# A change to a kernel

A Trainium2 kernel in raw Bass. Each change is traced through the code before it is run; then its result is given, and at the end why.

## The inputs

From the reference program:

~~~python
kernel_name = 'mk_decoder_preln_d1_seqx_r8_14d6cb'
~~~

The reference program's inputs, by name, type and shape:

~~~text
x: float32 [8, 128, 256]
ctx_2048: float32 [8, 128, 256]
L0_attn_W_dq: float32 [256, 128]
L0_attn_W_uq: float32 [128, 224]
L0_attn_W_qr: float32 [128, 32]
L0_attn_W_dkv: float32 [256, 170]
L0_attn_W_ukv: float32 [170, 480]
L0_attn_W_kr: float32 [256, 32]
L0_attn_W_o: float32 [256, 256]
L0_attn_q_ln_w: float32 [128]
L0_attn_q_ln_b: float32 [128]
L0_attn_kv_ln_w: float32 [170]
L0_attn_kv_ln_b: float32 [170]
L0_xattn_Wh: float32 [2, 128, 128]
L0_xattn_wg_w: float32 [256, 256]
L0_xattn_wo_w: float32 [256, 256]
L0_xattn_gn_gamma: float32 [256]
L0_xattn_gn_beta: float32 [256]
L0_ffn_gate_w: float32 [16, 256]
L0_ffn_w_gate_up: float32 [16, 256, 352]
L0_ffn_w_down: float32 [16, 176, 256]
L0_ffn_shared_gate_up: float32 [256, 704]
L0_ffn_shared_down: float32 [352, 256]
~~~

## The kernel

This version passes the check below. Parts that the changes do not touch are left out, as marked.

~~~python
import numpy as np
import concourse.bass as bass
from concourse import mybir
from contextlib import ExitStack
T = 128
B = 8
D = 256
KD = D // 128
H, DH = 16, 16
HN = 14
NOPE = HN * DH
ROPE = (H - HN) * DH
# ... lines 13 to 17 left out
CH = 4
NC = H // CH
# ... lines 20 to 22 left out
I = 176
# ... lines 24 to 30 left out
RB = 4
PAIRS = B // 2
EARLY = 6
C_ID, C_ROPE, C_HEAD, C_DECAY = 0, 128, 128 + 4 * DH, 128 + 4 * DH + 8
C_IOTA = C_DECAY + XH * T
C_N = C_IOTA + E
R_THR, R_LOW, R_BLK, R_SLOT, R_TOK, R_DUMMY = (int(v) for v in np.cumsum([0, B, E * E, BLOCKS, T, 2 * B]))
R_N = R_DUMMY + BLOCKS
def constants():
    c = np.zeros((128, C_N), np.float32)
    p = np.arange(128)
    c[:, C_ID:C_ID + 128] = np.eye(128)
    freqs = (1.0 / 10000.0 ** (np.arange(0, DH, 2, dtype=np.float32) / DH)).astype(np.float32)
# ... lines 44 to 50 stand in the diff
        decay = decay / np.sqrt(decay.sum(-1))[None, :] / np.sqrt(float(HD))
        c[:, C_DECAY + h * T:C_DECAY + (h + 1) * T] = decay.T
    c[:, C_IOTA:C_IOTA + E] = np.arange(E)
    return c
def routing_constants():
    c = np.zeros((128, R_N), np.float32)
    p = np.arange(128)[:, None]
    c[:, R_THR:R_THR + B] = 128.0 * np.arange(B)
    c[:, R_LOW:R_LOW + E * E] = (np.arange(E)[None, :] < np.arange(E)[:, None]).reshape(1, -1)
    c[:, R_BLK:R_BLK + BLOCKS] = np.arange(BLOCKS)
    c[:, R_SLOT:R_SLOT + T] = np.arange(T)
    c[:, R_TOK:R_TOK + B] = T * np.arange(B)
    c[:, R_TOK + B:R_TOK + 2 * B] = p + 1
    c[:, R_DUMMY:R_DUMMY + BLOCKS] = DUMMY + T * np.arange(BLOCKS) + p + 1
    return c
def bf16_constants():
    p = np.arange(128)
    c = np.concatenate([np.where(p[None, :] <= p[:, None], 0.0, MASKED), p[:, None] < p[None, :]], 1)
    return c.astype(mybir.dt.np(mybir.dt.bfloat16))
def decoder_layer(nc, x, ctx_in, table, table_b, table_r, w_m, w_q, w_kv, w_out, ln_q, ln_kv, wh, wg, wo, gn,
                  gate, w_gu, w_dn, s_gu_d, s_dn_d, out):
    f32, bf16, i32 = mybir.dt.float32, mybir.dt.bfloat16, mybir.dt.int32
    ALU, ACT, AX = mybir.AluOpType, mybir.ActivationFunctionType, mybir.AxisListType
    ctx = ExitStack()
    with ctx:
        def sb(name, shape, dt=f32):
            return ctx.enter_context(nc.sbuf_tensor(name, shape, dt))
# ... lines 78 to 81 left out
        tab = sb("tab", [128, C_N])
        wm_s = sb("wm_s", [128, KD, MW])
        idf = tab[:, C_ID:C_ID + 128]
        tabr = wm_s[:].rearrange("p k n -> p (k n)")[:, 0:R_N]
        tabb = sb("tabb", [128, 2 * 128], bf16)
        maskb, trib = (tabb[:, i * 128:(i + 1) * 128] for i in range(2))
# ... lines 88 to 91 left out
        wout_s = sb("wout_s", [128, KD, D])
        lnq_s = sb("lnq_s", [128, 2])
        lnkv_s = sb("lnkv_s", [KPH, 2, 2])
        wh_s = sb("wh_s", [128, XH, HD])
        wg_s = sb("wg_s", [128, KD, D])
        wo_s = sb("wo_s", [128, KD, D])
        gn_s = sb("gn_s", [128, KD, 2])
        gate_s = sb("gate_s", [128, KD, E])
        gu_s = sb("gu_s", [128, KD, E, 2 * I])
        dn_s = sb("dn_s", [IH, 2, E, D])
        sgu_s = sb("sgu_s", [128, KD, 2 * SI])
        x_s = sb("x_s", [128, B, D])
        x1_s = sb("x1_s", [128, B, D])
# ... lines 105 to 111 stand in the diff
        cqT = sb("cqT", [128, 2, T])
        ckvT = sb("ckvT", [KPH, 2, 2, T])
        qk = sb("qk", [128, 2, 2 * D])
# ... lines 115 to 122 stand in the diff
        o_s = sb("o_s", [128, 2, D])
        oT = sb("oT", [128, 2, KD, T])
        xb = sb("xb", [128, 2, D])
        bxT = sb("bxT", [128, 2, KD, T])
        cs = qx_s[:].rearrange("p b k t -> p (b k t)")[:, 0:B * D].rearrange("p (b d) -> p b d", b=B)
        cT = pr_s[:].rearrange("p r h t -> p (r h t)").rearrange("p (h j t) -> p h j t", h=XH, j=4)
        st = sb("st", [128, 2, 6])
        ag = sb("ag", [128, 2, 2, 2])
        ve = sb("ve", [128, 2, 2, 1])
        rs = sb("rs", [128, 2, 2, 1])
        agp = sb("agp", [128, 2, 2, 2, 2])
        vep = sb("vep", [128, 2, 2, 2])
        rsp = sb("rsp", [128, 2, 2, 2])
# ... lines 136 to 140 left out
        bank = [ctx.enter_context(nc.psum_tensor(f"bank{i}", [128, 512], f32)) for i in range(8)]
# ... lines 142 to 151 left out
        (pe_x_T, pe_latents, pe_latents_T, pe_keys_values, pe_queries, pe_qk_T, pe_scores, pe_probs_T,
         pe_weighed, pe_attn_T, pe_attn_out, pe_x1_T, pe_cross_queries, pe_cross_scores) = [sem(n) for n in (
            "pe_x_T pe_latents pe_latents_T pe_keys_values pe_queries pe_qk_T pe_scores pe_probs_T pe_weighed "
            "pe_attn_T pe_attn_out pe_x1_T pe_cross_queries pe_cross_scores").split()]
        pe_gates, act_gates = sem("pe_gates"), sem("act_gates")
        pe_ctx_T, pe_ctx_keys, pe_ctx_values = sem("pe_ctx_T"), sem("pe_ctx_keys"), sem("pe_ctx_values")
        chain = sem("chain")
        (dve_x_var, dve_x_normed, dve_queries, dve_masked, dve_row_max, dve_x1, dve_x1_var,
         dve_x1_normed, dve_latents_var, dve_latents_normed, dve_attn_normed) = [sem(n) for n in (
            "dve_x_var dve_x_normed dve_queries dve_masked dve_row_max dve_x1 dve_x1_var dve_x1_normed "
            "dve_latents_var dve_latents_normed dve_attn_normed").split()]
        (act_exp, act_keys_values, act_attn_T, act_x_T, act_qk_T, act_probs_T, act_x1_T,
         act_cross_queries, act_latents, act_ctx_T, act_ctx_keys, act_ctx_values) = [sem(n) for n in (
            "act_exp act_keys_values act_attn_T act_x_T act_qk_T act_probs_T act_x1_T act_cross_queries "
            "act_latents act_ctx_T act_ctx_keys act_ctx_values").split()]
        (pool_x_rstd, pool_latents_rstd, pool_x1_rstd, pool_keys_spread) = [sem(n) for n in (
            "pool_x_rstd pool_latents_rstd pool_x1_rstd pool_keys_spread").split()]
# ... lines 169 to 181 left out
        dma_gathered = [sem(f"dma_gathered{i}") for i in range(RB)]
        dma_scattered = [sem(f"dma_scattered{i}") for i in range(RB)]
# ... lines 184 to 189 left out
        def carve(t, cols):
            flat, at = t
            t[1] = at + cols
            return flat[:, at:at + cols]
        scr = [sc_s[:].rearrange("p r h t -> p (r h t)"), 0]
        prr = [pr_s[:].rearrange("p r h t -> p (r h t)"), 0]
        ptr = [prT[:].rearrange("p r h t -> p (r h t)"), 0]
        qtr = [qkT[:].rearrange("p r h t -> p (r h t)"), 0]
        qkr = [qk[:].rearrange("p r t -> p (r t)"), 0]
        aT = carve(scr, XH * T).rearrange("p (h t) -> p h t", h=XH)
        atmp = carve(scr, XH * T).rearrange("p (h t) -> p h t", h=XH)
# ... lines 201 to 207 left out
        lg = carve(qtr, B * E).rearrange("p (t e) -> p t e", t=B)
        ex = carve(qtr, B * E).rearrange("p (t e) -> p t e", t=B)
        prob = carve(qtr, B * E).rearrange("p (t e) -> p t e", t=B)
        s8 = sb("s8", [128, 8, B])
        oh = carve(qtr, 2 * B * E).rearrange("p (k t e) -> p k t e", k=2, t=B)
        t128 = carve(qtr, 2 * B * E).rearrange("p (k t e) -> p k t e", k=2, t=B)
        ohp = carve(qkr, 2 * B * E).rearrange("p (k t e) -> p k t e", k=2, t=B)
        mb = sb("mb", [128, B, E], bf16)
        cmp = carve(qkr, E * E).rearrange("p (a b) -> p a b", a=E)
        nb = sb("nb", [128, 3, E])
        posi = sb("posi", [128, 3, 2 * B], i32)
        posf = sb("posf", [128, 3, 2 * B])
        bcmp = carve(qkr, BLOCKS * E)[0:1, :].rearrange("p (a b) -> p a b", a=BLOCKS)
        be = sb("be", [1, 2, BLOCKS])
        bei = sb("bei", [1, BLOCKS], i32)
        shared_bank = [(6, 7), (3, 1)]
# ... lines 224 to 232 stand in the diff
        num_b = carve(qxr, 2 * B * BLOCKS).bitcast(bf16).rearrange("p (f n b) -> p f n b", f=2, n=2 * B)
        bx = carve(qxr, RB * D).rearrange("p (r n) -> p r n", r=RB)
        yg = [half.rearrange("p (r k d) -> p r k d", r=B // 2, k=2) for half in
              (cv_s[:].rearrange("p b h e -> p (b h e)"), gu_s[:].rearrange("p k e n -> p (k e n)")[:, 0:B * D])]
        yg = [yg[t // (B // 2)][:, t % (B // 2)] for t in range(B)]
        bs = carve(prr, 2 * I).rearrange("p (r n) -> p r n", r=2)
        bh = carve(prr, 2 * I).rearrange("p (r n) -> p r n", r=2)
        bhT = carve(ptr, 4 * T)[0:IH, :].rearrange("p (r k t) -> p r k t", r=2, k=2)
        idx = ptr[0][:, ptr[1]:].bitcast(i32)[:, 0:2 * BLOCKS].rearrange("p (k b) -> p k b", k=2)
        ids = ptr[0][:, ptr[1] + 64:ptr[1] + 64 + 4 * BLOCKS].rearrange("p (k b) -> p k b", k=4)
        def xpart(b):
            return [i for i, (lo, hi) in enumerate(XPARTS) if lo <= b < hi][0]
        block = ctx.enter_context(nc.Block())
        @block.sync
        def _(sp):
            xv = x.rearrange("b p d -> p b d")
            cv = ctx_in.rearrange("b p d -> p b d")
            sp.dma_start(x_s[:, 0:1, :], xv[:, 0:1, :]).then_inc(ld_x[0], 16)
            sp.dma_start(tab[:, C_ID:C_ID + 128], table[:, C_ID:C_ID + 128]).then_inc(ld_identity, 16)
            sp.dma_start(wm_s[:], w_m.rearrange("(k p) n -> p k n", p=128)).then_inc(ld_w_m, 16)
            sp.dma_start(cs[:, 0:4, :], cv[:, 0:4, :]).then_inc(ld_ctx0, 16)
            sp.dma_start(wh_s[:], wh.rearrange("h p n -> p h n")).then_inc(ld_wh, 16)
            sp.dma_start(tab[:, C_ROPE:], table[:, C_ROPE:]).then_inc(ld_table, 16)
            sp.dma_start(x_s[:, 1:3, :], xv[:, 1:3, :]).then_inc(ld_x[1], 16)
            sp.dma_start(wq_s[:], w_q).then_inc(ld_w_q, 16)
            sp.dma_start(tabb[:], table_b).then_inc(ld_table_b, 16)
            sp.dma_start(wkv_s[:], w_kv.rearrange("(k p) n -> p k n", p=KPH)).then_inc(ld_w_kv, 16)
            sp.dma_start(lnq_s[:], ln_q).then_inc(ld_ln, 16)
            sp.dma_start(lnkv_s[:], ln_kv.rearrange("(k p) n -> p k n", p=KPH)).then_inc(ld_ln, 16)
            sp.dma_start(x_s[:, 3:8, :], xv[:, 3:8, :]).then_inc(ld_x[2], 16)
            sp.dma_start(cs[:, 4:8, :], cv[:, 4:8, :]).then_inc(ld_ctx1, 16)
            sp.dma_start(wout_s[:], w_out.rearrange("(k p) n -> p k n", p=128)).then_inc(ld_w_out, 16)
            sp.dma_start(wg_s[:], wg.rearrange("(k p) n -> p k n", p=128)).then_inc(ld_wg_wo, 16)
            sp.dma_start(wo_s[:], wo.rearrange("(k p) n -> p k n", p=128)).then_inc(ld_wg_wo, 16)
            sp.dma_start(gn_s[:], gn.rearrange("(k p) n -> p k n", p=128)).then_inc(ld_wg_wo, 16)
            sp.dma_start(gate_s[:], gate.rearrange("(k p) n -> p k n", p=128)).then_inc(ld_gate, 16)
            sp.dma_start(sgu_s[:], s_gu_d.rearrange("(k p) n -> p k n", p=128)).then_inc(ld_shared, 16)
            for k in range(KD):
                for e in range(0, E, 4):
                    sp.dma_start(gu_s[:, k, e:e + 4, :],
                                 w_gu[e:e + 4, k * 128:(k + 1) * 128, :].rearrange("e p n -> p e n")).then_inc(ld_gate_up, 16)
            for k in range(2):
                for e in range(0, E, 8):
                    sp.dma_start(dn_s[:, k, e:e + 8, :],
# ... lines 277 to 283 stand in the diff
                sp.wait_ge(dve_ffn_in, q + 1)
                sp.dma_start(ffn_in[2 * q * T:2 * (q + 1) * T, :].rearrange("(b p) d -> p b d", b=2),
                             x1_s[:, 2 * q:2 * q + 2, :]).then_inc(dma_ffn_in, 16)
            for r in range(RB):
                sp.wait_ge(dma_scattered[r], 16 * len(range(r, BLOCKS, RB)))
            for t in range(B):
                sp.dma_start(yg[t],
                             expert_out[0:SLOTS, :].rearrange("(k b p) d -> b p k d", k=2, b=B)[t]).then_inc(dma_token_outputs[t], 16)
            sp.wait_ge(dma_out, 16 * B)
        @block.gpsimd
        def _(pool):
            nc.gpsimd.memset(halfpow[:], -0.5).then_inc(set_pool, 1)
            nc.gpsimd.memset(v_s[:, :, :, DH:DH + 1], 1.0).then_inc(set_pool, 1)
            pool.wait_ge(set_pool, 2)
            def rsqrt(kind, b, ready, done):
                pool.wait_ge(ready, b + 1)
                nc.gpsimd.tensor_tensor(rs[:, kind, b % 2, :], ve[:, kind, b % 2, :], halfpow[:, 0:1],
                                        ALU.pow).then_inc(done, 1)
            def rsqrt_latent(b):
                pool.wait_ge(dve_latents_var, b + 1)
                nc.gpsimd.tensor_tensor(rs2[:, b % 2, :], ve2[:, b % 2, :], halfpow[:], ALU.pow).then_inc(pool_latents_rstd, 1)
            def expand(b, g):
                pool.wait_ge(act_qk_T, b + 1)
                if b >= 2:
# ... lines 308 to 315 stand in the diff
            for i in range(-2, B + 2):
                if tiles(i - 2):
                    rsqrt(LX1, i - 2, dve_x1_var, pool_x1_rstd)
                if tiles(i + 2):
                    rsqrt_latent(i + 2)
                if tiles(i + 1):
                    expand(i + 1, 0)
                if 0 < i + 3 < B:
                    rsqrt(LX, i + 3, dve_x_var, pool_x_rstd)
                if tiles(i + 1):
                    expand(i + 1, 1)
            def rsqrt_pair(kind, q, ready, done):
                pool.wait_ge(ready, q + 1)
                nc.gpsimd.tensor_tensor(rsp[:, kind, q % 2, :], vep[:, kind, q % 2, :], halfpow[:], ALU.pow).then_inc(done, 1)
            def gate_mix(q):
# ... lines 331 to 334 left out
                nc.gpsimd.tensor_tensor(zT[q % 2][:], qx_s[:, 2 * q:2 * q + 2, 0:KD, :].rearrange("p b k t -> p k b t"),
                                        yT[q % 2][:], ALU.mult).then_inc(pool_gated, 1)
# ... lines 337 to 349 left out
            for f in range(2):
                last = nc.gpsimd.tensor_tensor(
                    num_b[:, f].rearrange("p (k t) b -> p k t b", k=2), num.rearrange("p (k t) b -> p k t b", k=2),
                    tabr[:, R_TOK + f * B:R_TOK + (f + 1) * B].unsqueeze(1).unsqueeze(3).to_broadcast([128, 2, B, BLOCKS]),
                    ALU.mult)
            last.then_inc(pool_block_numbers, 1)
            LAG = RB + 3
            pool.wait_ge(dma_ffn_in, 16 * PAIRS)
            pool.wait_ge(dve_rows, 1)
            for i in range(BLOCKS + LAG):
                if i < BLOCKS:
                    if i >= RB:
                        pool.wait_ge(pe_block_T, i - RB + 1)
                    pool.indirect_dma_start(bx[:, i % RB, :], None, ffn_in[:],
                                            bass.IndirectOffsetOnAxis(ap=idx[:, 0, i:i + 1], axis=0)).then_inc(dma_gathered[i % RB], 16)
                k = i - LAG
                if k >= 0:
                    pool.wait_ge(dve_expert_out, k + 1)
                    pool.indirect_dma_start(expert_out[:], bass.IndirectOffsetOnAxis(ap=idx[:, 1, k:k + 1], axis=0),
                                            by[:, k % RB, :], None).then_inc(dma_scattered[k % RB], 16)
        @block.tensor
        def _(pe):
            mm, tr = nc.tensor.matmul, nc.tensor.transpose
# ... lines 373 to 379 left out
            def front_project(b):
# ... lines 381 to 383 left out
                for k in range(KD):
                    last = mm(bank[4][:, 0:MW], xT[:, b % 2, k, :], wm_s[:, k, :], start=k == 0, stop=k == KD - 1)
# ... lines 386 to 393 left out
            def keys_values(b):
                pe.wait_ge(act_latents, b + 1)
                if b >= 3:
                    pe.wait_ge(act_attn_T, b - 2)
                for k in range(2):
                    last = mm(bank[3][:, 0:NOPE + D], ckvT[:, b % 2, k, :], wkv_s[:, k, :], start=k == 0, stop=k == 1)
                last.then_inc(pe_keys_values, 1)
                mm(bank[4][:, 0:QW], cqT[:, b % 2, :], wq_s[:], start=True, stop=True).then_inc(pe_queries, 1)
            def qk_transpose(b):
                pe.wait_ge(dve_queries, b + 1)
                pe.wait_ge(act_keys_values, b + 1)
                pe.wait_ge(act_x_T, min(b + 2, B))
# ... lines 406 to 423 stand in the diff
                    pe.wait_ge(act_probs_T, n)
                for h in range(CH):
                    last = tr(bank[2][:, h * T:(h + 1) * T], pr_s[:, n % 2, h, :], idf)
                last.then_inc(pe_probs_T, 1)
            def weigh_values(n):
                b, c = n // NC, n % NC
                pe.wait_ge(act_probs_T, n + 1)
                if c == 0 and b >= 1:
                    pe.wait_ge(dve_attn_normed, b)
                for h in range(CH):
                    hh = c * CH + h
                    last = mm(bank[6][:, hh * (DH + 1):(hh + 1) * (DH + 1)], prT[:, n % 2, h, :],
                              v_s[:, b % 3, hh, :], start=True, stop=True)
                last.then_inc(pe_weighed, 1)
            def out_bank(b):
                return bank[3] if b < B - 1 else bank[0]
            def out_transpose(b):
# ... lines 441 to 443 left out
                if b == B - 1:
                    pe.wait_ge(dve_masked, NC * B)
# ... lines 446 to 448 left out
            def out_project(b):
                pe.wait_ge(act_attn_T, b + 1)
                pe.wait_ge(act_keys_values, min(b + 4, B))
                for k in range(KD):
                    last = mm(out_bank(b)[:, 0:D], oT[:, b % 2, k, :], wout_s[:, k, :], start=k == 0, stop=k == KD - 1)
# ... lines 454 to 459 left out
            def cross_queries(b):
                pe.wait_ge(act_x1_T, b + 1)
                pe.wait_ge(act_qk_T, min(b + 4, B))
                if b == B - 1:
                    pe.wait_ge(dve_masked, NC * B)
                for h in range(XH):
                    last = mm(bank[5 if b < B - 1 else 1][:, h * T:(h + 1) * T], wh_s[:, h, :], qx_s[:, b, XH + h, :],
                              start=True, stop=True)
                last.then_inc(pe_cross_queries, 1)
            def cross_scores(b):
                pe.wait_ge(act_cross_queries, b + 1)
                for h in range(XH):
                    last = mm(bank[7][:, h * T:(h + 1) * T], ck_s[:, h, b, :], qx_s[:, b, h, :],
                              start=b == 0 and h == 0, stop=b == B - 1, skip_group_check=True)
                last.then_inc(pe_cross_scores, 1)
            def ctx_part(g, step):
# ... lines 476 to 481 left out
                if step == 1:
                    pe.wait_ge(ld_wh, 16)
                    for h in range(XH):
                        pe.wait_ge(act_ctx_T, XH * g + h + 1)
                        if g:
                            pe.wait_ge(act_ctx_values, 2)
                        mm(bank[h][:], wh_s[:, h, :], cT[:, h, :, :], start=True, stop=True).then_inc(pe_ctx_keys, 1)
                if step == 2:
                    pe.wait_ge(act_ctx_keys, XH * (g + 1))
                    for j in range(4):
                        for h in range(XH):
                            last = mm(bank[1 + j // 2][:, (j % 2) * D + h * HD:(j % 2) * D + (h + 1) * HD],
# ... lines 494 to 496 left out
            def gates(q, m):
                if q < 2 and m == 0:
                    pe.wait_ge(act_gates, 1) if q else pe.wait_ge(dve_queries, B)
                if q == 3 and m == 0:
                    pe.wait_ge(act_cross_queries, B - 1)
                for k in range(KD):
                    last = mm(bank[gate_bank[q]][:, 2 * m * T:2 * (m + 1) * T], wg_s[:, k, m * 128:(m + 1) * 128],
                              qx_s[:, 2 * q:2 * q + 2, XH + k, :], start=k == 0, stop=k == KD - 1)
                if m == KD - 1:
                    last.then_inc(pe_gates, 1)
            def cross_residual(q):
                if q == 0:
                    pe.wait_ge(act_x1_T, B - 1)
                if q >= 2:
                    pe.wait_ge(act_x2, q - 1)
                mm(bank[cross_bank[q % 2]][:], idf, x1_s[:, 2 * q:2 * q + 2, :].rearrange("p b d -> p (b d)"),
# ... lines 513 to 520 stand in the diff
                    weigh_values(n - 3)
            pe.wait_ge(ld_identity, 16)
            front_transpose(0)
            pe.wait_ge(ld_w_m, 16)
            front_project(0)
            ctx_part(0, 0)
            ctx_part(0, 1)
            latent_transpose(0)
            ctx_part(0, 2)
            pe.wait_ge(ld_w_q, 16)
            pe.wait_ge(ld_w_kv, 16)
            front_transpose(1)
            keys_values(0)
            ctx_part(1, 0)
            front_project(1)
            qk_transpose(0)
            ctx_part(1, 1)
            latent_transpose(1)
# ... lines 539 to 560 stand in the diff
                if tiles(i - 2):
                    cross_transpose(i - 2)
                if tiles(i - 3):
                    cross_scores(i - 3)
                if i == B - 2:
                    gates(0, 0)
                attention(NC * i + 3)
                if i == B - 2:
                    gates(0, 1)
                if i == B - 1:
                    gates(1, 0)
                if tiles(i - 1):
                    out_transpose(i - 1)
# ... lines 574 to 578 left out
            attention(NC * B)
            attention(NC * B + 1)
            attention(NC * B + 2)
# ... lines 582 to 595 left out
            def cross_mix(q):
                pe.wait_ge(dve_decayed, 1)
                o = bank[mix_bank[q]][:].rearrange("p (b h e) -> p b h e", b=2, h=XH)
                for h in range(XH):
                    last = mm(o[:, :, h, :], aT[:, h, :], cv_s[:, 2 * q:2 * q + 2, h, :],
# ... lines 601 to 610 left out
            def cross_out(q):
                pe.wait_ge(pool_gated, q + 1)
                for b in range(2):
                    for k in range(KD):
                        last = mm(bank[cross_bank[q % 2]][:, b * D:(b + 1) * D], zT[q % 2][:, k, b, :], wo_s[:, k, :],
# ... lines 616 to 626 left out
            def router(q):
                pe.wait_ge(act_ffn_in_T, q + 1)
                for b in (2 * q, 2 * q + 1):
                    for k in range(KD):
                        last = mm(bank[5][:, b * E:(b + 1) * E], xfT[:, k, b, :], gate_s[:, k, :],
                                  start=k == 0, stop=k == KD - 1)
                last.then_inc(pe_logits, 1)
            def shared_gate(b):
                pe.wait_ge(act_ffn_in_T, b // 2 + 1)
                pe.wait_ge(dve_shared_hidden, b - 1) if b >= 2 else pe.wait_ge(act_x2, (b + 1) * PAIRS // 2)
                for k in range(KD):
                    last = mm(bank[shared_bank[b % 2][0]][:, 0:SI], xfT[:, k, b, :], sgu_s[:, k, 0:SI],
                              start=k == 0, stop=k == KD - 1)
                last.then_inc(pe_shared_gate, 1)
            def shared_up(b):
                for k in range(KD):
                    last = mm(bank[shared_bank[b % 2][1]][:, 0:SI], xfT[:, k, b, :], sgu_s[:, k, SI:2 * SI],
# ... lines 644 to 652 left out
            def shared_down(b):
# ... lines 654 to 656 left out
                for k in range(3):
                    r = min(128, SI - k * 128)
                    last = mm(bank[0][:, 0:D], shT[0:r, b % 2, k, :], sdn_s[0:r, k, :], start=k == 0, stop=k == 2)
                last.then_inc(pe_shared_down, 1)
            def count_pairs():
# ... lines 662 to 664 left out
                for t in range(B - 1):
                    mm(rank[:, (t + 1) * E:].rearrange("p (t e) -> p t e", e=E), onesb[:],
                       mb[:, t:t + 1, :].to_broadcast([128, B - 1 - t, E]), start=t == 0, stop=False,
                       skip_group_check=True)
                mm(rank, trib, mb[:].rearrange("p t e -> p (t e)"), start=False, stop=True, skip_group_check=True)
                for t in range(B):
                    last = mm(bank[2][:, B * E:(B + 1) * E], onesb[:], mb[:, t, :], start=t == 0, stop=t == B - 1)
                last.then_inc(pe_counts, 1)
            def slot_table():
                pe.wait_ge(dve_slot_hot, 1)
                pe.wait_ge(pool_block_numbers, 1)
                for k in range(2):
                    for t in range(B):
                        for f in range(2):
                            last = mm(bank[5][:, k * BLOCKS:(k + 1) * BLOCKS], hot[:, k * B + t, :],
# ... lines 680 to 695 left out
            def expert_up(i, par, e):
# ... lines 697 to 699 left out
                for k in range(KD):
                    last = mm(bank[2 + par][:, 0:2 * I], bxT[:, par, k, :], gu_s[:, k, bass.ds(e, 1), :],
                              start=k == 0, stop=k == KD - 1)
                last.then_inc(pe_expert_up, 1)
            def expert_down(i, par, e):
                pe.wait_ge(act_hidden_T, i + 1)
                for k in range(2):
                    last = mm(bank[4 + par][:, 0:D], bhT[:, par, k, :], dn_s[:, k, bass.ds(e, 1), :],
                              start=k == 0, stop=k == 1)
                last.then_inc(pe_expert_down, 1)
            expert_reg = [pe.alloc_register(f"expert{j}") for j in range(RB)]
# ... lines 711 to 714 left out
            def step(i, j, nth):
                par = j % 2
                block_transpose((j + 3) % RB, nth + (j + 3) // RB, i + 1)
                expert_up(i, par, expert((j + 2) % RB))
                read_expert(i + 1, (j + 3) % RB)
                hidden_transpose(i - 1, 1 - par)
                expert_down(i - 2, par, expert(j % RB))
# ... lines 722 to 773 left out
            FULL = (BLOCKS - 3) // RB
            with pe.Fori(0, FULL) as nth:
                for j in range(RB):
                    step(nth * RB + (j + 2), j, nth)
            for i in range(RB * FULL + 2, BLOCKS - 1):
                step(i, i - 2 - RB * FULL, FULL)
            i = BLOCKS - 1
            expert_up(i, i % 2, expert(i % RB))
            hidden_transpose(i - 1, 1 - i % 2)
            expert_down(i - 2, i % 2, expert((i - 2) % RB))
            hidden_transpose(i, i % 2)
            expert_down(i - 1, 1 - i % 2, expert((i - 1) % RB))
            pe.wait_ge(dve_expert_out, i - 1)
            expert_down(i, i % 2, expert(i % RB))
# ... lines 788 to 790 left out
                if b + 1 < B:
                    shared_gate(b + 1)
                pe.wait_ge(dve_expert_out, BLOCKS)
                shared_transpose(b)
                if b + 1 < B:
                    shared_up(b + 1)
                shared_down(b)
        @block.scalar
        def _(act):
            copy = lambda o, i: nc.scalar.activation(o, i, ACT.Copy)
            def exps(n):
                act.wait_ge(dve_row_max, n + 1)
# ... lines 803 to 810 stand in the diff
                if b >= 2:
                    act.wait_ge(pe_qk_T, b - 1)
                if b >= 3:
                    act.wait_ge(pe_weighed, NC * (b - 2))
                copy(qk[:, b % 2, D:D + NOPE], bank[3][:, 0:NOPE])
                copy(v_s[:, b % 3, :, 0:DH], bank[3][:, NOPE:NOPE + D].rearrange("p (h d) -> p h d", h=H)).then_inc(act_keys_values, 1)
            def ot_out(b):
                act.wait_ge(pe_attn_T, b + 1)
                if b >= 2:
                    act.wait_ge(pe_attn_out, b - 1)
                copy(oT[:, b % 2, :, :].rearrange("p k t -> p (k t)"), bank[3 if b < B - 1 else 0][:, 0:D]).then_inc(act_attn_T, 1)
            def xT_out(b):
# ... lines 823 to 826 left out
            def qkT_out(b):
                act.wait_ge(pe_qk_T, b + 1)
                if b >= 2:
                    act.wait_ge(pe_scores, NC * (b - 1))
                    act.wait_ge(pool_keys_spread, 2 * (b - 1))
                copy(qkT[:, b % 2, :, :].rearrange("p k t -> p (k t)"), bank[5][:, 0:4 * T]).then_inc(act_qk_T, 1)
            def prT_out(n):
                act.wait_ge(pe_probs_T, n + 1)
                if n >= 2:
                    act.wait_ge(pe_weighed, n - 1)
# ... lines 837 to 850 left out
            def latents_out(b):
# ... lines 852 to 854 left out
                nc.scalar.activation(cqT[:, b % 2, :], bank[4][:, 0:T], ACT.Identity, scale=lnq_s[:, 0:1], bias=lnq_s[:, 1:2])
                for k in range(2):
                    last = nc.scalar.activation(ckvT[:, b % 2, k, :], bank[4][0:KPH, (k + 1) * T:(k + 2) * T],
                                                ACT.Identity, scale=lnkv_s[:, k, 0:1], bias=lnkv_s[:, k, 1:2])
                last.then_inc(act_latents, 1)
            def ctx_out(g, step):
# ... lines 861 to 870 left out
                if step == 2:
                    for j in range(2):
                        act.wait_ge(pe_ctx_values, 2 * g + j + 1)
                        copy(cv_s[:, 4 * g + 2 * j:4 * g + 2 * j + 2, :, :].rearrange("p j h t -> p (j h t)"),
                             bank[1 + j][:]).then_inc(act_ctx_values, 1)
            tiles = lambda b: 0 <= b < B
            def attention(n):
                if 0 <= n - 2 < NC * B:
                    prT_out(n - 2)
                if 0 <= n < NC * B:
# ... lines 881 to 894 left out
            for i in range(B):
                attention(NC * i)
# ... lines 897 to 900 left out
                attention(NC * i + 1)
                attention(NC * i + 2)
# ... lines 903 to 906 left out
                if i >= 0:
                    prT_out(NC * i + 1)
# ... lines 909 to 912 left out
                exps(NC * i + 3)
# ... lines 914 to 917 left out
            attention(NC * B)
            attention(NC * B + 1)
# ... lines 920 to 927 left out
            def yT_out(q):
# ... lines 929 to 931 left out
                for k in range(KD):
                    last = nc.scalar.activation(yT[q % 2][:, k, :, :].rearrange("p b t -> p (b t)"),
                                                bank[2][:, 2 * k * T:2 * (k + 1) * T],
                                                ACT.Identity, scale=gn_s[:, k, 0:1], bias=gn_s[:, k, 1:2])
# ... lines 936 to 947 left out
            def shT_out(b):
# ... lines 949 to 951 left out
                copy(shT[:, b % 2, 0:2, :].rearrange("p k t -> p (k t)"), bank[4][:, 0:2 * T])
                copy(shT[0:SI - 256, b % 2, 2, :], bank[4][0:SI - 256, 2 * T:3 * T]).then_inc(act_shared_T, 1)
# ... lines 954 to 967 left out
            nc.scalar.activation(ex, lg, ACT.Exp).then_inc(act_router_exp, 1)
# ... lines 969 to 1005 left out
        def _(dve):
# ... lines 1007 to 1011 left out
                dve.wait_ge(chain, count[0])
            def variance(kind, b, src, eps, done):
                link(V.bn_stats(st[:, 0, :], src))
                link(V.bn_aggr(ag[:, kind, b % 2, :], st[:, 0, :]))
                V.tensor_scalar_add(ve[:, kind, b % 2, :], ag[:, kind, b % 2, 1:2], eps).then_inc(done, 1)
            def normalize(kind, b, o, src):
                return V.tensor_scalar(o, src, ag[:, kind, b % 2, 0:1], rs[:, kind, b % 2, :], ALU.subtract, ALU.mult)
            def x_variance(b):
                dve.wait_ge(ld_x[xpart(b)], 16)
                variance(LX, b, x_s[:, b, :], LN_EPS, dve_x_var)
            def x_normalize(b):
                dve.wait_ge(pool_x_rstd, b + 1)
# ... lines 1024 to 1038 stand in the diff
                V.tensor_tensor(dst, t[:, 0:ROPE], t[:, ROPE:2 * ROPE], ALU.add).then_inc(done, 1)
            def q_out(b):
                dve.wait_ge(pe_queries, b + 1)
                if b >= 2:
                    dve.wait_ge(pe_qk_T, b - 1)
                link(V.tensor_copy(qk[:, b % 2, 0:NOPE], bank[4][:, 0:NOPE]))
                rope(b % 2, 0, bank[4][:, NOPE:NOPE + 2 * ROPE], qk[:, b % 2, NOPE:D], dve_queries)
            def latent_variance(b):
                dve.wait_ge(pe_latents, b + 1)
                V.bn_stats(st[:, 0, :], bank[4][:, 0:QP])
                link(V.bn_stats(st[:, 1, :], bank[4][:, QP:QP + KP]))
                V.bn_aggr(ag2[:, b % 2, 0, :], st[:, 0, :])
                link(V.bn_aggr(ag2[:, b % 2, 1, :], st[:, 1, :]))
                V.tensor_scalar_add(ve2[:, b % 2, :], ag2[:, b % 2, :, 1], LN_EPS).then_inc(dve_latents_var, 1)
            def latent_normalize(b):
# ... lines 1054 to 1057 left out
                for j, (lo, hi) in enumerate(((0, QP), (QP, QP + KP))):
                    V.tensor_scalar(lat[:, b % 2, lo:hi], bank[4][:, lo:hi], ag2[:, b % 2, j, 0:1],
                                    rs2[:, b % 2, j:j + 1], ALU.subtract, ALU.mult)
                rope(b % 2, 1, bank[4][:, QP + KP:MW], qk[:, b % 2, D + NOPE:2 * D], dve_latents_normed)
            def out_normalize(b):
                o = bank[6][:, 0:H * (DH + 1)].rearrange("p (h d) -> p h d", h=H)
                dve.wait_ge(pe_weighed, NC * (b + 1))
                link(V.reciprocal(rden[:, b % 2, :], o[:, :, DH]))
                if b >= 2:
                    dve.wait_ge(pe_attn_T, b - 1)
                V.tensor_tensor(o_s[:, b % 2, :].rearrange("p (h d) -> p h d", h=H), o[:, :, 0:DH],
                                rden[:, b % 2, :].unsqueeze(2).to_broadcast([128, H, DH]), ALU.mult).then_inc(dve_attn_normed, 1)
            def residual_attention(b):
                dve.wait_ge(pe_attn_out, b + 1)
                V.tensor_tensor(x1_s[:, b, :], bank[3 if b < B - 1 else 0][:, 0:D], x_s[:, b, :], ALU.add).then_inc(dve_x1, 1)
                dve.wait_ge(dve_x1, b + 1)
                variance(LX1, b, x1_s[:, b, :], LN_EPS, dve_x1_var)
            def x1_normalize(b):
                dve.wait_ge(pool_x1_rstd, b + 1)
                if b >= 2:
                    dve.wait_ge(pe_x1_T, b - 1)
                normalize(LX1, b, xb[:, b % 2, :], x1_s[:, b, :]).then_inc(dve_x1_normed, 1)
            V.memset(onesb[:], 1.0).then_inc(set_ones, 1)
            x_variance(0)
            x_normalize(0)
# ... lines 1083 to 1109 stand in the diff
            x1_normalize(B - 2)
            out_normalize(B - 1)
            residual_attention(B - 1)
            x1_normalize(B - 1)
            dve.wait_ge(pe_cross_scores, B)
            link(V.tensor_tensor(atmp, bank[7][:, 0:XH * T].rearrange("p (h t) -> p h t", h=XH),
                                 tab[:, C_DECAY:C_DECAY + XH * T].rearrange("p (h t) -> p h t", h=XH), ALU.mult))
            link(V.scalar_tensor_tensor(aT, atmp, -1.0, atmp, ALU.mult, ALU.max))
            V.tensor_scalar_max(aT, aT, 1.0).then_inc(dve_decayed, 1)
            def variance_pair(kind, q, src, eps, done):
                V.bn_stats(st[:, 0, :], src[:, 0, :])
                link(V.bn_stats(st[:, 1, :], src[:, 1, :]))
                V.bn_aggr(agp[:, kind, q % 2, 0, :], st[:, 0, :])
                link(V.bn_aggr(agp[:, kind, q % 2, 1, :], st[:, 1, :]))
                V.tensor_scalar_add(vep[:, kind, q % 2, :], agp[:, kind, q % 2, :, 1], eps).then_inc(done, 1)
            def normalize_pair(kind, q, o, src):
                for b in range(2):
                    last = V.tensor_scalar(o[:, b, :], src[:, b, :], agp[:, kind, q % 2, b, 0:1],
                                           rsp[:, kind, q % 2, b:b + 1], ALU.subtract, ALU.mult)
# ... lines 1129 to 1148 left out
            def shared_mul(b):
# ... lines 1150 to 1153 left out
                V.tensor_tensor(sh[:, b % 2, :], bank[shared_bank[b % 2][1]][:, 0:SI], sg[:, b % 2, :],
                                ALU.mult).then_inc(dve_shared_hidden, 1)
# ... lines 1156 to 1174 left out
            iota = tab[:, C_IOTA:C_IOTA + E].unsqueeze(1).to_broadcast([128, B, E])
            wide = lambda s: s.unsqueeze(2).to_broadcast([128, B, E])
# ... lines 1177 to 1180 left out
            link(V.reduce_max(s8[:, 4, :], logits, AX.X))
            V.tensor_tensor(lg, logits, wide(s8[:, 4, :]), ALU.subtract).then_inc(dve_logits, 1)
            dve.wait_ge(act_router_exp, 1)
            link(V.reduce_sum(s8[:, 5, :], ex, AX.X))
            link(V.reciprocal(s8[:, 6, :], s8[:, 5, :]))
            link(V.tensor_tensor(prob, ex, wide(s8[:, 6, :]), ALU.mult))
            def best(k):
                link(V.reduce_max(top_w[k], prob, AX.X))
                link(V.tensor_tensor(t128[:, 0], prob, wide(top_w[k]), ALU.is_lt))
                link(V.scalar_tensor_tensor(t128[:, 1], t128[:, 0], float(E), iota, ALU.mult, ALU.add))
                link(V.tensor_reduce(top_i[k], t128[:, 1], op=ALU.min, axis=AX.X))
# ... lines 1192 to 1194 left out
            link(V.scalar_tensor_tensor(prob, oh[:, 0], -2.0, prob, ALU.mult, ALU.add))
# ... lines 1196 to 1202 left out
            link(V.tensor_tensor(c, bank[2][:, B * E:(B + 1) * E].unsqueeze(2).to_broadcast([128, E, B]),
                                 tabr[:, R_THR:R_THR + B].unsqueeze(1).to_broadcast([128, E, B]), ALU.is_gt))
            link(V.reduce_sum(nb[:, 0, :], c, AX.X))
            link(V.tensor_tensor(cmp, nb[:, 0, :].unsqueeze(1).to_broadcast([128, E, E]),
                                 tabr[:, R_LOW:R_LOW + E * E].rearrange("p (a b) -> p a b", a=E), ALU.mult))
            link(V.reduce_sum(nb[:, 1, :], cmp, AX.X))
            link(V.tensor_scalar_mul(nb[:, 2, :], nb[:, 1, :], float(T)))
            shared_add(1)
            link(V.tensor_tensor(t128[:, 0], bank[2][:, 0:B * E].rearrange("p (t e) -> p t e", e=E),
                                 nb[:, 2, :].unsqueeze(1).to_broadcast([128, B, E]), ALU.add))
            link(V.tensor_tensor(ohp, t128[:, 0:1].to_broadcast([128, 2, B, E]), oh, ALU.mult))
            link(V.reduce_sum(posf[:, 0, :], ohp.rearrange("p k t e -> p (k t) e"), AX.X))
# ... lines 1215 to 1220 left out
            V.tensor_tensor(num, tabr[:, R_BLK:R_BLK + BLOCKS].unsqueeze(1).to_broadcast([128, 2 * B, BLOCKS]),
                                 posf[:, 2, :].unsqueeze(2).to_broadcast([128, 2 * B, BLOCKS]), ALU.is_equal).then_inc(dve_block_hot, 1)
            V.tensor_tensor(hot, tabr[:, R_SLOT:R_SLOT + T].unsqueeze(1).to_broadcast([128, 2 * B, T]),
                            posf[:, 1, :].unsqueeze(2).to_broadcast([128, 2 * B, T]), ALU.is_equal).then_inc(dve_slot_hot, 1)
            shared_mul(4)
            shared_add(3)
            link(V.tensor_tensor(bcmp, nb[0:1, 1, :].unsqueeze(1).to_broadcast([1, BLOCKS, E]),
                                 tabr[0:1, R_BLK:R_BLK + BLOCKS].unsqueeze(2).to_broadcast([1, BLOCKS, E]), ALU.is_le))
            link(V.reduce_sum(be[:, 0, :], bcmp, AX.X))
# ... lines 1230 to 1234 left out
            link(V.tensor_scalar(ids[:, 2, :], ids[:, 0, :], 0.0, float(B * T), ALU.is_gt, ALU.mult))
            V.tensor_scalar(idx[:, 0, :], ids[:, 1, :], -1.0, 0.0, ALU.add, ALU.max)
            link(V.scalar_tensor_tensor(ids[:, 3, :], ids[:, 1, :], 0.0, tabr[:, R_DUMMY:R_DUMMY + BLOCKS],
                                        ALU.is_equal, ALU.mult))
# ... lines 1239 to 1248 left out
            def h_mul(i, par, first=False):
# ... lines 1250 to 1252 left out
                V.tensor_tensor(bh[:, par, :], bank[2 + par][:, I:2 * I], bs[:, par, :], ALU.mult).then_inc(dve_hidden, 1)
            def y_out(i, par, slot, nth):
                dve.wait_ge(pe_expert_down, i + 1)
                if not (isinstance(i, int) and i < RB):
                    dve.wait_ge(dma_scattered[slot], 16 * nth)
                V.tensor_copy(by[:, slot, :], bank[4 + par][:, 0:D]).then_inc(dve_expert_out, 1)
# ... lines 1259 to 1263 left out
            for i in range(2, RB + 2):
# ... lines 1265 to 1267 left out
            FULL = (BLOCKS - 3 - RB) // RB
            with dve.Fori(0, FULL) as n:
                for j in range(RB):
                    i = n * RB + (j + RB + 2)
# ... lines 1272 to 1274 left out
            for i in range(RB * (FULL + 1) + 2, BLOCKS + 2):
# ... lines 1276 to 1279 left out
                y_out(i - 2, i % 2, (i - 2) % RB, (i - 2) // RB)
            shared_mul(EARLY)
            shared_mul(EARLY + 1)
            for t in range(0, B, 2):
# ... lines 1284 to 1288 left out
                for k in range(2):
                    for u in (t, t + 1):
                        dve.wait_ge(dve_first_sum, u + 1) if k else dve.wait_ge(dma_token_outputs[u], 16)
                        V.scalar_tensor_tensor(x_s[:, u, :], yg[u][:, k, :], top_w[k][:, u:u + 1], x_s[:, u, :],
                                               ALU.mult, ALU.add).then_inc(dve_second_sum if k else dve_first_sum, 1)
def kernel(**inputs):
# ... lines 1295 to 1299 left out
    def swapped(w):
        return w.reshape(w.shape[0], -1, 2, DH // 2)[:, :, ::-1, :].reshape(w.shape)
# ... lines 1302 to 1334 left out
~~~

## The check

Each version is built for the chip and then run in the instruction-level simulator with its race detector on. The run must end, and the outputs must be finite and agree with the reference within bounds. A version can fail by a data race, a semaphore race, a deadlock, NaN or inf, wrong values, a read of memory that it has not written, or a refusal by the build. The simulator fills memory that was never written with NaN and refuses most reads of bytes that still belong to an earlier tile.

## Change 1, to the kernel above

~~~diff
--- before.py
+++ after.py
@@ -44,7 +44,7 @@
     ang = p.astype(np.float32)[:, None] * freqs[None, :]
     cos, sin = np.cos(ang), np.sin(ang)
     c[:, C_ROPE:C_ROPE + 4 * DH] = np.concatenate([cos, cos, cos, cos, -sin, sin, -sin, sin], 1)
-    c[:, C_HEAD:C_HEAD + 8] = p[:, None] // DH == np.arange(8)[None, :]
+    c[:, C_HEAD:C_HEAD + CH] = (p[:, None] // DH) % CH == np.arange(CH)[None, :]
     for h in range(XH):
         expo = (p[None, :] - p[:, None]).astype(np.float64)
         decay = np.where(expo <= 0, (1.0 - 2.0 ** (-5.0 - h)) ** expo, 0.0)
@@ -105,7 +105,7 @@
         qx_s = sb("qx_s", [128, B, 4, T])
         ck_s = sb("ck_s", [128, XH, B, T])
         cv_s = sb("cv_s", [128, B, XH, HD])
-        kbd = sb("kbd", [128, 2, 2, 8, T])
+        kbd = sb("kbd", [128, 2, 2, CH, T])
         xh = sb("xh", [128, 2, D])
         xT = sb("xT", [128, 2, KD, T])
         lat = sb("lat", [128, 2, QP + KP])
@@ -115,8 +115,8 @@
         rope_t = sb("rope_t", [128, 2, 2, 2 * ROPE])
         v_s = sb("v_s", [128, 3, H, DH + 1])
         qkT = sb("qkT", [128, 2, 4, T])
-        mx = sb("mx", [128, 2, CH])
-        sc_s = sb("sc_s", [128, 2, CH, T])
+        mx = sb("mx", [128, 4, CH])
+        sc_s = sb("sc_s", [128, 4, CH, T])
         pr_s = sb("pr_s", [128, 2, CH, T])
         prT = sb("prT", [128, 2, CH, T])
         rden = sb("rden", [128, 2, H])
@@ -224,9 +224,9 @@
         spare = [kbd[:].rearrange("p a g h t -> p (a g h t)"), 0]
         sg = carve(spare, 2 * SI).rearrange("p (r n) -> p r n", r=2)
         sh = carve(spare, 2 * SI).rearrange("p (r n) -> p r n", r=2)
-        shT = carve(spare, 6 * T).rearrange("p (r k t) -> p r k t", r=2, k=3)
-        sdn_s = carve(spare, 3 * D).rearrange("p (k n) -> p k n", k=3)
-        by = carve(spare, RB * D).rearrange("p (r n) -> p r n", r=RB)
+        shT = sb("shT", [128, 2, 3, T])
+        sdn_s = v_s[:].rearrange("p r h d -> p (r h d)")[:, 0:3 * D].rearrange("p (k n) -> p k n", k=3)
+        by = scr[0][:, 2 * CH * T:2 * CH * T + RB * D].rearrange("p (r n) -> p r n", r=RB)
         qxr = [qx_s[:].rearrange("p b k t -> p (b k t)"), 0]
         hot = carve(qxr, B * T).bitcast(bf16).rearrange("p (n t) -> p n t", n=2 * B)
         num = carve(qxr, 2 * B * BLOCKS).rearrange("p (n b) -> p n b", n=2 * B)
@@ -277,7 +277,7 @@
                                  w_dn[e:e + 8, k * IH:(k + 1) * IH, :].rearrange("e p n -> p e n")).then_inc(ld_down, 16)
             sp.wait_ge(pe_latents, B)
             sp.dma_start(tabr, table_r).then_inc(ld_table_r, 16)
-            sp.wait_ge(pe_scores, NC * B)
+            sp.wait_ge(pe_weighed, NC * B)
             sp.dma_start(sdn_s[:, 0:2, :], s_dn_d[0:256, :].rearrange("(k p) n -> p k n", p=128)).then_inc(ld_shared, 16)
             sp.dma_start(sdn_s[0:SI - 256, 2, :], s_dn_d[256:SI, :]).then_inc(ld_shared, 16)
             for q in range(PAIRS):
@@ -308,8 +308,8 @@
                     pool.wait_ge(pe_scores, NC * (b - 2) + 2 * (g + 1))
                 nc.gpsimd.tensor_tensor(
                     kbd[:, b % 2, g, :, :],
-                    qkT[:, b % 2, 2 + g, :].unsqueeze(1).to_broadcast([128, 8, T]),
-                    tab[:, C_HEAD:C_HEAD + 8].unsqueeze(2).to_broadcast([128, 8, T]), ALU.mult).then_inc(pool_keys_spread, 1)
+                    qkT[:, b % 2, 2 + g, :].unsqueeze(1).to_broadcast([128, CH, T]),
+                    tab[:, C_HEAD:C_HEAD + CH].unsqueeze(2).to_broadcast([128, CH, T]), ALU.mult).then_inc(pool_keys_spread, 1)
             rsqrt(LX, 0, dve_x_var, pool_x_rstd)
             pool.wait_ge(ld_table, 16)
             tiles = lambda b: 0 <= b < B
@@ -406,18 +406,17 @@
                 for k in range(4):
                     last = tr(bank[5][:, k * T:(k + 1) * T], qk[:, b % 2, k * 128:(k + 1) * 128], idf)
                 last.then_inc(pe_qk_T, 1)
-            def scores(n):
-                b, c = n // NC, n % NC
-                g = c // 2
-                if c == 0:
+            def score_pair(m):
+                b, g = m // 2, m % 2
+                if g == 0:
                     pe.wait_ge(act_qk_T, b + 1)
-                if c % 2 == 0:
-                    pe.wait_ge(pool_keys_spread, 2 * b + g + 1)
-                if n >= 2:
-                    pe.wait_ge(dve_masked, n - 1)
-                h0 = (c % 2) * CH
-                o = bank[n % 2][:].rearrange("p (h k) -> p h k", h=CH)
-                mm(o, qkT[:, b % 2, g, :], kbd[:, b % 2, g, h0:h0 + CH, :], start=True, stop=True).then_inc(pe_scores, 1)
+                pe.wait_ge(pool_keys_spread, m + 1)
+                if m >= 1:
+                    pe.wait_ge(dve_masked, 2 * m)
+                for half in range(2):
+                    rows = slice(64 * half, 64 * half + 64)
+                    o = bank[half][:].rearrange("p (h k) -> p h k", h=CH)
+                    mm(o, qkT[rows, b % 2, g, :], kbd[rows, b % 2, g, :, :], start=True, stop=True).then_inc(pe_scores, 1)
             def prob_transpose(n):
                 pe.wait_ge(act_exp, n + 1)
                 if n >= 1:
@@ -513,8 +512,6 @@
                    start=True, stop=False, skip_group_check=True)
             tiles = lambda b: 0 <= b < B
             def attention(n):
-                if 0 <= n < NC * B:
-                    scores(n)
                 if 0 <= n - 2 < NC * B:
                     prob_transpose(n - 2)
                 if 0 <= n - 3 < NC * B:
@@ -539,22 +536,23 @@
             ctx_part(1, 2)
             pe.wait_ge(ld_table_b, 16)
             pe.wait_ge(act_ctx_keys, 4)
+            pe.wait_ge(act_ctx_values, 4)
             for i in range(B):
                 if i == 2:
                     pe.wait_ge(ld_w_out, 16)
                     pe.wait_ge(ld_wg_wo, 48)
+                score_pair(2 * i)
                 attention(NC * i)
                 if tiles(i + 1):
                     keys_values(i + 1)
                 if tiles(i + 2):
                     front_transpose(i + 2)
-                if i == 0:
-                    pe.wait_ge(act_ctx_values, 4)
                 attention(NC * i + 1)
                 if tiles(i - 2):
                     out_project(i - 2)
                 if tiles(i + 2):
                     front_project(i + 2)
+                score_pair(2 * i + 1)
                 attention(NC * i + 2)
                 if tiles(i + 1):
                     qk_transpose(i + 1)
@@ -803,8 +801,8 @@
                 if n >= 2:
                     act.wait_ge(pe_probs_T, n - 1)
                 for h in range(CH):
-                    last = nc.scalar.activation(pr_s[:, n % 2, h, :], sc_s[:, n % 2, h, :], ACT.Exp,
-                                                bias=mx[:, n % 2, h:h + 1])
+                    last = nc.scalar.activation(pr_s[:, n % 2, h, :], sc_s[:, n % 4, h, :], ACT.Exp,
+                                                bias=mx[:, n % 4, h:h + 1])
                 last.then_inc(act_exp, 1)
             def kv_out(b):
                 act.wait_ge(pe_keys_values, b + 1)
@@ -1024,15 +1022,16 @@
                 if b >= 2:
                     dve.wait_ge(pe_x_T, b - 1)
                 normalize(LX, b, xh[:, b % 2, :], x_s[:, b, :]).then_inc(dve_x_normed, 1)
-            def mask_max(n):
+            def mask(n):
                 s = bank[n % 2][:].rearrange("p (h k) -> p h k", h=CH)
                 dve.wait_ge(pe_scores, n + 1)
-                if n >= 2:
-                    dve.wait_ge(act_exp, n - 1)
-                V.scalar_tensor_tensor(sc_s[:, n % 2, :, :], s, DH ** -0.5, maskb.unsqueeze(1).to_broadcast([128, CH, T]),
+                if n >= 4:
+                    dve.wait_ge(act_exp, n - 3)
+                V.scalar_tensor_tensor(sc_s[:, n % 4, :, :], s, DH ** -0.5, maskb.unsqueeze(1).to_broadcast([128, CH, T]),
                                        ALU.mult, ALU.add).then_inc(dve_masked, 1)
+            def row_max(n):
                 dve.wait_ge(dve_masked, n + 1)
-                V.tensor_reduce(mx[:, n % 2, :], sc_s[:, n % 2, :, :], op=ALU.max, axis=AX.X, negate=True).then_inc(dve_row_max, 1)
+                V.tensor_reduce(mx[:, n % 4, :], sc_s[:, n % 4, :, :], op=ALU.max, axis=AX.X, negate=True).then_inc(dve_row_max, 1)
             def rope(par, which, src, dst, done):
                 t = rope_t[:, par, which, :]
                 link(V.tensor_tensor(t, src, tab[:, C_ROPE:C_ROPE + 2 * ROPE], ALU.mult))
@@ -1083,27 +1082,28 @@
             dve.wait_ge(ld_table, 16)
             dve.wait_ge(ld_table_b, 16)
             tiles = lambda b: 0 <= b < B
-            def chunk(n):
-                if 0 <= n < NC * B:
-                    mask_max(n)
+            def pair(m):
+                if m >= 0:
+                    mask(2 * m)
+                    mask(2 * m + 1)
+                    row_max(2 * m)
+                    row_max(2 * m + 1)
             for i in range(-2, B):
-                chunk(NC * i)
+                pair(2 * i)
                 if 0 < i + 2 < B:
                     x_normalize(i + 2)
                 if tiles(i + 1):
                     q_out(i + 1)
-                chunk(NC * i + 1)
                 if tiles(i - 2):
                     residual_attention(i - 2)
                     x1_normalize(i - 2)
-                chunk(NC * i + 2)
+                pair(2 * i + 1)
                 if tiles(i + 2):
                     latent_variance(i + 2)
                 if tiles(i - 1):
                     out_normalize(i - 1)
                 if tiles(i + 2):
                     latent_normalize(i + 2)
-                chunk(NC * i + 3)
                 if 0 < i + 3 < B:
                     x_variance(i + 3)
             residual_attention(B - 2)
~~~

### Trace

1. Hunks in order.
- `constants`: head mask column h becomes `(p // DH) % CH == h`, 4 columns written.
- `kbd` goes from 8 head slots to 4; `mx` and `sc_s` go from 2 slots to 4.
- `shT` gets its own buffer; `sdn_s` moves onto `v_s`; `by` moves onto the upper part of `sc_s`.
- sync queue: the `sdn_s` load waits on `pe_weighed` instead of `pe_scores`.
- gpsimd: `expand` writes 4 head slots.
- tensor: `scores(n)` becomes `score_pair(m)`, two 64-row matmuls into banks 0 and 1; the `act_ctx_values` wait moves ahead of the loop.
- scalar: `exps` reads slot `n % 4`.
- vector: `mask_max` splits into `mask` and `row_max`; `chunk` becomes `pair`.

2. Head mapping. Does bank `half` hold the heads its consumer expects? Block g of `qkT` holds 128/16 = 8 heads. Rows 0-63 are the first four, rows 64-127 the last four. `(p // 16) % 4` gives 0..3 in each half, so on rows 64-79 only slot 0 is non-zero. The contraction over 64 rows therefore gives head `8g + 4*half + h`. The consumer has n = 2m + half, c = 2g + half and `hh = c * CH + h`, the same head. For n = 7: m = 3, b = 1, g = 1, half = 1, heads 12-15. The mapping agrees.

3. Matmul operands. `qkT[rows, b % 2, g, :]` is [64,128], `kbd[rows, b % 2, g, :, :]` is [64,4,128], and the output is [128,4,128], exactly 512 fp32, one bank. Both inputs start at partition 0 or 64. The Trainium skill (TensorE: Matmul & The Clock Gate) allows row tiles starting at 0/32/64/96, with lhsT and rhs at matching partitions. The two row tiles could run together; PSUM forbids different row tiles of one tiling mode in the same bank and quadrant at once. Here the banks are `bank[half]`, 0 and 1, so that rule is kept.
Both matmuls use `start=True, stop=True`, each alone in its bank, so no partial sum is lost.

4. Bank reuse. Can m overwrite a bank before it is read? `score_pair(1)` waits `dve_masked` 2, both masks of pair 0; m = 8 waits 16; m = 15 waits 30. `mask(n)` waits `pe_scores` n + 1: bank 0 needs 2m + 1, bank 1 needs 2m + 2. Both increments come from TensorE, whose matmuls complete in program order by the same skill page, so 2m + 1 cannot be reached by the second half alone. VectorE may read bank 0 while bank 1 is written; the banks differ.
Before m = 0, banks 0 and 1 carry context products. `act_ctx_keys` 4 and now `act_ctx_values` 4 precede `score_pair(0)`, so both banks are evacuated.

5. Does the moved `act_ctx_values` wait hang? It needs the scalar queue to run `ctx_out(1, 2)` without an `exps(0)` ahead of it. The producer matmuls, `ctx_part(1, 2)`, precede the wait on TensorE. The scalar prelude call lies in omitted lines 881-894, ahead of that queue's `for i in range(B)`; its placement is not visible. The printed code shows no cycle, but some uncertainty remains.

6. Loop order for i = 0. TensorE issues pair 0, `keys_values(1)`, `front_transpose(2)`, `front_project(2)`, pair 1, then `attention(2)`. VectorE does masks 0,1 and row maxima 0,1, then `x_normalize(2)`, `q_out(1)`, then pair 1. Pair 1 needs `pool_keys_spread` 2, from `expand(0, 1)`. Ahead of it on gpsimd is `rsqrt(LX, 2)`, fed by `x_variance(2)` in VectorE iteration -1. No cycle there.

7. Middle trip, i = 3. Pair 6 waits `dve_masked` 12, reached by `mask(11)` in VectorE iteration 2. `mask(12)` and `mask(13)` wait `act_exp` 9 and 10. `exps(9)` waits `pe_probs_T` 8, from `prob_transpose(7)` in TensorE iteration 2. Then come `q_out(4)`, `residual_attention(1)` and pair 7. TensorE issues `out_project(1)` and `front_project(5)` before `score_pair(7)`, so the residual is not behind the pair. Pair 7 waits `dve_masked` 14, from `mask(13)`, already ahead of `q_out(4)`. `mask(15)` waits `act_exp` 12, that is `exps(11)`, whose `pe_probs_T` 10 comes from `prob_transpose(9)` in TensorE iteration 2.
`out_normalize(2)` waits `pe_weighed` 12, from `weigh_values(11)` in `attention(14)`, after `score_pair(7)`; VectorE reaches it after pair 7. The order is acyclic. Scores 4i + 2 keep their old place behind `front_project`, and 4i + 1 and 4i + 3 only move earlier, so scalar work behind them is not newly blocked.

8. Last trip, i = 7: pairs 14 and 15, the latter waiting `dve_masked` 30. Masks reach 32. `out_transpose(B - 1)` and `cross_queries(B - 1)` wait `NC * B` = 32 before taking banks 0 and 1. Negative i gives pair indices -4..-1, skipped by `if m >= 0`.

9. Slots. `sc_s[n % 4]` is rewritten after `act_exp` n - 3, completion of `exps(n - 4)`. That exp had waited `dve_row_max` n - 3, so the older reduce is finished too. `mx[n % 4]` is written after the same wait on the same queue. `row_max(n)` waits `dve_masked` n + 1, so the VectorE read-after-write has its semaphore.

10. gpsimd. `expand(b, g)` waits `pe_scores` 4(b - 2) + 2(g + 1). For b = 2, g = 0 that is 2, both halves of m = 0; for g = 1 it is 4, both halves of m = 1. The product is [128,4,128] on all sides. Mask columns 4-7 are zero and unread.

11. Storage under `by`. `sc_s` is now 4*4*128 = 2048 columns, and `by` is 1024..2047 (RB*D = 4*256). Carves from `scr` fitted the former 1024, so they stay below it. Could `y_out` write while `exps(31)` reads slot 3? `prob_transpose(31)` waits `act_exp` 32, `weigh_values(31)` follows, and `out_normalize(7)` on VectorE waits `pe_weighed` 32 long before `y_out`. Ordered.

12. `spare` is now 2*2*4*128 = 2048 columns; `sg` and `sh` take 4*SI. Three K pieces bound SI by 384, so at most 1536. It fits. `shT` is written by `shT_out`, rows 0-127 for k = 0,1 and `0:SI - 256` for k = 2; `shared_down` reads the same rows.

13. `sdn_s` on `v_s`: 3*16*17 = 816 columns against 768. Readers of `v_s` are `weigh_values`, all complete at `pe_weighed` 32. Writers are `kv_out`, ordered to TensorE by `qk_transpose`'s `act_keys_values` wait, and the gpsimd ones memset, ordered by `set_pool` 2 before the rsqrt results feeding everything. The DMA thus starts after all of them. `pe_weighed` 32 needs nothing the sync queue issues later, so no hang follows.

14. Space: `kbd` falls 8192 bytes per partition; `sc_s` adds 4096, `mx` 32 and `shT` 3072. The net is -992 bytes.

15. Weighing. Every printed reuse is closed by a wait. The riskiest new access is the `sdn_s` load over `v_s`, closed by `sp.wait_ge(pe_weighed, NC * B)`; next are the row-tiled writes, closed by separate banks and `dve_masked` 2m. The remaining doubt is the omitted scalar prelude behind step 5. The forecast is a pass.

Verdict before the run: it passes the check (chance of passing: 88 in 100).

### Result

The version passed the check. It also gave the right result on a Trainium2 chip.

## Why change 1 passed

A near version failed with a data race:

~~~text
PsumBankConflict: PSUM bank conflict (core 0): Activation READ(bank1) and the earlier PE WRITE(bank1) both use PSUM bank 1, partitions 0-31, and nothing orders them: the earlier instruction is PE instruction #59 and engine Activation is only synchronized with PE instructions through #53.
Prior Instruction I-578 :  PE Matmult out=[dt.float32@bank1_set:[[512, 128], [1, 512]]] in=[dt.float32@kbd_set+131072:[[2048, 64], [1, 512]], dt.float32@qkT_set+65536:[[1024, 64], [1, 128]]] start_tensor_calc=True stop_tensor_calc=True tile_size=(64, 128) tile_position=(64, 0)  update:S[pe_scores]++1
[cut]
~~~

From that version to this one:

~~~diff
--- before.py
+++ after.py
@@ -537,4 +537,5 @@
             pe.wait_ge(ld_table_b, 16)
             pe.wait_ge(act_ctx_keys, 4)
+            pe.wait_ge(act_ctx_values, 4)
             for i in range(B):
                 if i == 2:
@@ -547,6 +548,4 @@
                 if tiles(i + 2):
                     front_transpose(i + 2)
-                if i == 0:
-                    pe.wait_ge(act_ctx_values, 4)
                 attention(NC * i + 1)
                 if tiles(i - 2):
~~~

The easiest place to break was the first score pair. In the former kernel `scores(0)` wrote bank 0 and `scores(1)` wrote bank 1, and `pe.wait_ge(act_ctx_values, 4)` stood between them, just before `attention(NC * i + 1)`. `score_pair(0)` now writes both banks at the head of iteration 0. Bank 1 still holds context values: `ctx_part(1, 2)` writes `bank[1 + j // 2]`, and ScalarE evacuates it with `copy(..., bank[1 + j][:]).then_inc(act_ctx_values, 1)`.

The near version kept the wait in its old place, behind `score_pair(0)`. Its message names a PE matmult with `tile_position=(64, 0)` reading `kbd` and `qkT`, output in bank 1 and updating `pe_scores`: the second half of a pair. It names an Activation READ of bank 1 that nothing orders with it. The message as cut here does not show the reading instruction. The repair identifies it: only the `act_ctx_values` wait moves, and the copies of `ctx_out` step 2 raise that semaphore, one of each two reading bank 1.

The passing version puts the `act_ctx_values` wait before the loop, so all four copies have finished before either half is written. The deciding rule is on the PSUM skill page: two engines must not access one bank and quadrant at once, and semaphores must keep them apart.

The trace in hindsight. The forecast was right. Step 4 decided it: `act_ctx_keys` 4 and `act_ctx_values` 4 both precede `score_pair(0)`, so bank 1 is evacuated. The reuse in step 4, m = 8 waiting 16 and m = 15 waiting 30, recounts; so do the 2048 columns of `sc_s` and of `kbd`, the 816 against 768 for `sdn_s`, and the net -992 bytes. Step 5 left the scalar prelude open because it rested on omitted lines; the completed run settles that the moved wait does not hang. Step 12 bounded SI by 384 from the three-piece loop, its value not being printed.

To carry over. When one issue step starts writing two PSUM banks that were written in separate steps, check that every wait guarding the second bank's earlier reader now stands before the combined write.
